# A change to a kernel

A Trainium2 kernel in raw Bass. Each change is traced through the code before it is run; then its result is given, and at the end why.

## The inputs

From the reference program:

~~~python
kernel_name = 'mk_xattn_ffn_d2_seqx_r4_788ec7'
~~~

The reference program's inputs, by name, type and shape:

~~~text
x: float32 [32, 128, 512]
ctx_2048: float32 [32, 128, 512]
L0_xattn_w: float32 [512]
L0_xattn_u: float32 [512]
L0_ffn_Wa: float32 [512, 1536]
L0_ffn_Wp: float32 [512, 512]
L0_ffn_w_std: float32 [16]
L0_ffn_w_rec: float32 [16]
L1_xattn_Wi: float32 [1536, 16]
L1_xattn_bi: float32 [16]
L1_xattn_Wf: float32 [1536, 16]
L1_xattn_bf: float32 [16]
L1_xattn_ln_scale: float32 [512]
L1_ffn_gate_w: float32 [512, 32]
L1_ffn_w_gate: float32 [32, 512, 192]
L1_ffn_w_up: float32 [32, 512, 192]
L1_ffn_w_down: float32 [32, 192, 512]
~~~

## The kernel

This version passes the check below. Parts that the changes do not touch are left out, as marked.

~~~python
from contextlib import ExitStack
import concourse.bass as bass
# ... lines 3 to 8 stand in the diff
P = 128
NEG = -1.0e30
# ... lines 11 to 17 stand in the diff
    DH = D // H
    DS = DH - R
    KC = D // P
    E = gate_w.shape[1]
    INTER = w_gate.shape[2]
    I2 = INTER - P
    CAP = 2 * (B * T * 8 // E)
    assert T == P and H == 16 and DH == 32 and KC == 4 and E == 32 and INTER == 192
# ... lines 26 to 40 stand in the diff
            ident = sb("ident", [P, P])
            identb = sb("identb", [P, P], BF16)
            onesf = sb("onesf", [P, P])
            onesb = sb("onesb", [P, P], BF16)
# ... lines 45 to 99 left out
            pr = sb("pr", [P, 4, 4, T])
            pT = sb("pT", [P, 4, 4, T])
            on = sb("on", [P, D])
# ... lines 103 to 136 left out
            hw = sb("hw", [P, D])
            x3 = sb("x3", [P, D])
            zn = sb("zn", [P, D])
            zT = sb("zT", [P, KC, T])
            nmx = sb("nmx", [P, 1])
            er = sb("er", [P, E])
            top = sb("top", [P, 8])
            er2 = sb("er2", [P, E])
            sel = sb("sel", [P, E])
            selb = sb("selb", [P, E], BF16)
            selacc = sb("selacc", [P, E], BF16)
# ... lines 148 to 153 stand in the diff
            const_ready = sem("const_ready")
            tabs_ready = sem("tabs_ready")
            act_step = sem("act_step")
            dve_step = sem("dve_step")
            pool_step = sem("pool_step")
# ... lines 159 to 225 left out
            x3_go = sem("x3_go")
            x3_stored = sem("x3_stored")
# ... lines 228 to 234 stand in the diff
            sel_ready = sem("sel_ready")
# ... lines 236 to 244 stand in the diff
            def _(sp):
                sp.dma_start(wch[:, :], w.rearrange("(k p) -> p k", p=P), allow_slow_non_contiguous=True).then_inc(small_loaded, 16)
# ... lines 247 to 252 left out
                q_end, k_end, v_end, ql_end = H * DS, 2 * H * DS, 2 * H * DS + D, 2 * H * DS + D + H * R
                for k in range(KC):
                    for j, (c0, l0) in enumerate([(0, v_end), (q_end, ql_end)]):
                        sp.dma_start(wqk[:, k, j, :, 0:DS],
                                     wa_v[:, k, c0:c0 + H * DS].rearrange("p (h d) -> p h d", h=H)).then_inc(wa_loaded, 16)
                        sp.dma_start(wraw[:, (2 * k + j) * H * R:(2 * k + j + 1) * H * R],
# ... lines 259 to 264 stand in the diff
                    v_ = W_.rearrange("(j k p) n -> p j k n", j=3, p=P)
                    for k in range(KC):
                        sp.dma_start(wg[:, 0, k, c0:c0 + H], v_[:, 0, k, :]).then_inc(wg_loaded, 16)
                        sp.dma_start(wg[:, 1, k, c0:c0 + H], v_[:, 1, k, :]).then_inc(wg_loaded, 16)
                        sp.dma_start(cm[:, a, 0, k * H:(k + 1) * H], v_[:, 2, k, :]).then_inc(wg_loaded, 16)
# ... lines 270 to 273 left out
                def load(i):
                    sp.wait_ge(x_free, 1)
                    sp.sem_inc(x_free, -1)
                    sp.dma_start(xt[:, :], x[bass.ds(i, 1)].rearrange("a p d -> p (a d)")).then_inc(x_loaded, 16)
                    sp.wait_ge(ct_free, 1)
                    sp.sem_inc(ct_free, -1)
                    sp.dma_start(ct[:, :], ctx_in[bass.ds(i, 1)].rearrange("a p d -> p (a d)")).then_inc(ctx_loaded, 16)
# ... lines 281 to 287 stand in the diff
                sp.wait_ge(x_free, 1)
                sp.sem_inc(x_free, -1)
                sp.wait_ge(ct_free, 1)
                sp.sem_inc(ct_free, -1)
                store(nb - 1)
            @block.gpsimd
            def _(pool):
                pool.memset(wg[:, :, :, :], 0.0).then_inc(masks_ready, 1)
                pool.memset(ident[:, :], 0.0)
                pool.memset(onesf[:, :], 1.0)
                pool.memset(onesb[:, :], 1.0)
# ... lines 299 to 302 left out
                pool.memset(selacc[:, :], 0.0)
                pool.memset(ar[:, :], 0.0)
                pool.memset(ind[:, :, :], 0.0)
                pool.memset(bd[:, :, :, :], 0.0).then_inc(pool_step, 1)
                pool.wait_ge(pool_step, 1)
                pool.sem_inc(pool_step, -1)
                pool.memset(ar[0:H, :], 1.0)
                pool.affine_select(out=ident[:, :], in_=ident[:, :], compare_op=ALU.not_equal, fill=1.0, base=0,
                                   pattern=[[-1, P]], channel_multiplier=1)
                pool.affine_select(out=identb[:, :], in_=zerob[:, 0, :], compare_op=ALU.not_equal, fill=1.0, base=0,
                                   pattern=[[-1, P]], channel_multiplier=1)
                pool.affine_select(out=ustrict[:, :], in_=zerob[:, 0, :], compare_op=ALU.is_ge, fill=1.0, base=0,
                                   pattern=[[-1, P]], channel_multiplier=1)
                pool.affine_select(out=mask_ts[:, :, :], in_=zerob[:, :, :], compare_op=ALU.is_ge, fill=NEG, base=0,
                                   pattern=[[0, 4], [-1, P]], channel_multiplier=1)
                pool.affine_select(out=mask_st[:, :, :], in_=zerob[:, :, :], compare_op=ALU.is_ge, fill=NEG, base=0,
                                   pattern=[[0, 4], [1, P]], channel_multiplier=-1)
                pool.affine_select(out=ind[:, :, :], in_=ind[:, :, :], compare_op=ALU.not_equal, fill=1.0, base=0,
                                   pattern=[[-1, 4], [-4, 4]], channel_multiplier=1).then_inc(pool_step, 1)
                pool.wait_ge(pool_step, 1)
                pool.sem_inc(pool_step, -1)
                pool.affine_select(out=bd[32:32 + H, :, :, :], in_=bd[32:32 + H, :, :, :],
                                   compare_op=ALU.not_equal, fill=1.0, base=0,
                                   pattern=[[-1, 4], [-4, 4], [0, T]], channel_multiplier=1).then_inc(pool_step, 1)
                pool.wait_ge(pool_step, 1)
                pool.sem_inc(pool_step, -1)
                pool.iota(steps[:, :], pattern=[[1, T]], base=0, channel_multiplier=0,
# ... lines 330 to 337 stand in the diff
                    pool.wait_ge(e_ready, 1)
                    pool.sem_inc(e_ready, -1)
                    pool.tensor_tensor(gg[:, :, :], gam[:, :, :], ex[:, :, :], ALU.mult).then_inc(g_ready, 1)
                    pool.tensor_tensor(cc[:, :, :], zc[:, :, :], ex[:, :, :], ALU.mult).then_inc(c_ready, 1)
# ... lines 342 to 349 left out
                def c2():
                    pool.wait_ge(m_ready, 1)
                    pool.sem_inc(m_ready, -1)
                    pool.tensor_tensor(bd[0:H, :, :, :].rearrange("h r c t -> h (r c) t"),
                                       ind[:, :, :].rearrange("h r c -> h (r c)").unsqueeze(2).to_broadcast([H, 16, T]),
                                       ncmx[:, :].unsqueeze(1).to_broadcast([H, 16, T]), ALU.mult).then_inc(bd_ready, 1)
                def c5():
                    pool.wait_ge(hn_ready, 1)
                    pool.sem_inc(hn_ready, -1)
                    pool.tensor_tensor(hw[:, :], hn[:, :, :].rearrange("p h d -> p (h d)"), lnsc[:, :], ALU.mult).then_inc(pool_step, 1)
                    pool.wait_ge(pool_step, 1)
                    pool.sem_inc(pool_step, -1)
# ... lines 362 to 378 stand in the diff
            def _(act):
                act.preload_act_table_set("natural_log_exp_and_others")
# ... lines 381 to 385 left out
                for k in range(KC):
                    act.activation(gam[:, k, :], steps[:, :], ACT.Exp, scale=nwpos[:, k:k + 1])
# ... lines 388 to 391 left out
                act.activation(srl[:, 0:2, :], hs_[:, 0:2, :], ACT.Ln).then_inc(act_step, 1)
                act.wait_ge(act_step, 1)
                act.sem_inc(act_step, -1)
                act.activation(srl[:, 2:4, :], srl[:, 0:2, :], ACT.Exp, scale=0.5).then_inc(srs_ready, 1)
                def rstd_of(n, eps):
                    act.wait_ge((st0, st1, st2, st3)[n], 1)
                    act.sem_inc((st0, st1, st2, st3)[n], -1)
                    act.activation(lnv[n][:, :], mv[n][:, 1:2], ACT.Ln, bias=eps[:, :]).then_inc(act_step, 1)
# ... lines 400 to 454 left out
                def c2():
# ... lines 456 to 470 left out
                    act.activation(efm[:, :], fm[:, :], ACT.Exp, scale=-1.0).then_inc(efm_ready, 1)
# ... lines 472 to 477 left out
                def c5():
# ... lines 479 to 483 left out
                    act.activation(hlv[:, :], hvar[:, :], ACT.Ln, scale=1.0 / DH, bias=eps6[:, :]).then_inc(act_step, 1)
                    act.wait_ge(act_step, 1)
                    act.sem_inc(act_step, -1)
                    act.activation(hrs[:, :], hlv[:, :], ACT.Exp, scale=-0.5).then_inc(hrs_ready, 1)
                def d1(i):
# ... lines 489 to 501 stand in the diff
                a1()
                a2()
# ... lines 504 to 507 left out
                with act.Fori(1, nb) as i:
# ... lines 509 to 516 left out
                    d1(i - 1)
                    a6()
                    a7()
                c1()
                c2()
# ... lines 522 to 529 stand in the diff
                pe.sem_inc(const_ready, -1)
                def turn(bank, src, signal):
                    for c in range(4):
                        m = pe.transpose(ps[:, bank, c * P:(c + 1) * P], src(c), ident[:, :])
                    m.then_inc(signal, 1)
# ... lines 535 to 652 left out
                def d1():
                    pe.wait_ge(zn_ready, 1)
                    pe.sem_inc(zn_ready, -1)
                    turn(6, lambda c: zn[:, c * P:(c + 1) * P], zT_ps)
                    pe.wait_ge(zT_ready, 1)
                    pe.sem_inc(zT_ready, -1)
                    for k in range(KC):
                        m = pe.matmul(ps[:, 7, 0:E], zT[:, k, :], gw[:, k, :], start=(k == 0), stop=(k == KC - 1))
                    m.then_inc(rl_ps, 1)
                    pe.wait_ge(sel_ready, 1)
                    pe.sem_inc(sel_ready, -1)
                    pe.matmul(ps[:, 7, 64:64 + E], ustrict[:, :], selb[:, :], start=True, stop=False)
                    pe.matmul(ps[:, 7, 64:64 + E], onesb[:, :], selacc[:, :], start=False, stop=True).then_inc(pos_ps, 1)
# ... lines 666 to 672 left out
                with pe.Fori(1, nb):
# ... lines 674 to 680 left out
                    d1()
                    a6()
                    a7()
                c1()
                c2()
# ... lines 686 to 691 stand in the diff
                dve.sem_inc(const_ready, -1)
                dve.wait_ge(small_loaded, 64)
# ... lines 694 to 697 left out
                dve.tensor_scalar(nwpos[:, :], wch[:, :], 0.0, -1.0, ALU.max, ALU.mult)
# ... lines 699 to 701 left out
                dve.tensor_tensor(uw[:, :], uch[:, :], wpos[:, :], ALU.add).then_inc(dve_step, 1)
                dve.wait_ge(dve_step, 1)
                dve.sem_inc(dve_step, -1)
                for k in range(KC):
                    dve.tensor_scalar(zc[:, k, :], steps[:, :], nwpos[:, k:k + 1], uw[:, k:k + 1], ALU.mult, ALU.add).then_inc(dve_step, 1)
# ... lines 707 to 748 left out
                for k in range(KC):
                    low = [wraw[:, (2 * k + j) * H * R:(2 * k + j + 1) * H * R].rearrange("p (h d) -> p h d", h=H)
                           for j in range(2)]
                    m_ = srl[:, 1, :].unsqueeze(2).to_broadcast([P, H, R])
# ... lines 753 to 896 left out
                def c5():
# ... lines 898 to 908 left out
                    dve.tensor_scalar(nrm[:, :], nrm2[:, :], 1e-6, None, ALU.add).then_inc(dve_step, 1)
# ... lines 910 to 914 left out
                    dve.tensor_tensor(hh[:, :, :].rearrange("p (b h) d -> p b h d", b=2), raw[:, :, :, 0:DH],
                                      rn[:, :].rearrange("p (b h) -> p b h", b=2).unsqueeze(3).to_broadcast([P, 2, 8, DH]),
                                      ALU.mult).then_inc(dve_step, 1)
                    dve.wait_ge(dve_step, 1)
                    dve.sem_inc(dve_step, -1)
                    dve.tensor_reduce(hmu[:, :], hh[:, :, :], AX.X, ALU.add).then_inc(dve_step, 1)
                    dve.wait_ge(dve_step, 1)
                    dve.sem_inc(dve_step, -1)
                    dve.tensor_scalar(hmu2[:, :], hmu[:, :], 1.0 / DH, None, ALU.mult).then_inc(dve_step, 1)
                    dve.wait_ge(dve_step, 1)
                    dve.sem_inc(dve_step, -1)
                    dve.tensor_tensor(hc[:, :, :], hh[:, :, :], wide(hmu2, DH), ALU.subtract).then_inc(hc_ready, 1)
                    dve.wait_ge(hsq_ready, 1)
                    dve.sem_inc(hsq_ready, -1)
                    dve.tensor_reduce(hvar[:, :], hsq[:, :, :], AX.X, ALU.add).then_inc(hvar_ready, 1)
# ... lines 930 to 939 stand in the diff
                    dve.tensor_reduce(nmx[:, :], ps[:, 7, 0:E], AX.X, ALU.max, negate=True).then_inc(nmx_ready, 1)
                    dve.wait_ge(er_ready, 1)
                    dve.sem_inc(er_ready, -1)
                    dve.max(top[:, :], er[:, :]).then_inc(dve_step, 1)
                    dve.wait_ge(dve_step, 1)
                    dve.sem_inc(dve_step, -1)
                    dve.match_replace(er2[:, :], top[:, :], er[:, :], -1.0).then_inc(dve_step, 1)
                    dve.wait_ge(dve_step, 1)
                    dve.sem_inc(dve_step, -1)
                    dve.tensor_scalar(sel[:, :], er2[:, :], 0.0, None, ALU.is_lt)
                    dve.tensor_scalar(selb[:, :], er2[:, :], 0.0, None, ALU.is_lt).then_inc(sel_ready, 1)
                    dve.tensor_reduce(s8[:, :], top[:, :], AX.X, ALU.add).then_inc(dve_step, 1)
                    dve.wait_ge(dve_step, 1)
                    dve.sem_inc(dve_step, -1)
# ... lines 954 to 976 stand in the diff
                    c3()
                    a3()
# ... lines 979 to 1138 stand in the diff
def kernel(**inputs):
    import numpy as _np
# ... lines 1141 to 1145 left out
    for name in _INS:
        a = _np.ascontiguousarray(inputs[name])
        arrays[f"in_{name}_dram"] = a
        args.append(nc.dram_tensor(f"in_{name}_dram", a.shape, _mybir.dt.from_np(a.dtype), kind="ExternalInput").ap())
    out = nc.dram_tensor("out_0_dram", (32, 128, 512), _mybir.dt.float32, kind="ExternalOutput").ap()
# ... lines 1151 to 1153 left out
~~~

## The check

Each version is built for the chip and then run in the instruction-level simulator with its race detector on. The run must end, and the outputs must be finite and agree with the reference within bounds. A version can fail by a data race, a semaphore race, a deadlock, NaN or inf, wrong values, a read of memory that it has not written, or a refusal by the build. The simulator fills memory that was never written with NaN and refuses most reads of bytes that still belong to an earlier tile. The race detector takes semaphore waits and drains, with what follows from them, as order. Queue order serves between TensorE's matmuls and transposes, except in the row-tile case below; on another engine it does not order a compute instruction's write after an earlier compute instruction's read, whatever the distance. It also counts as data races, when nothing orders them, two engines on one PSUM bank and 32-partition quadrant, reads included; two matmuls from different row tiles of one tiling mode into one bank and quadrant; and two Pool instructions in which different Q7 cores both read or both write the same 16 partitions, the cores being counted from each operand's start partition. A wait on an engine's compute instruction covers its earlier compute instructions. Most reads of SBUF or PSUM bytes last written under another tensor's name are refused, padding included.

## Change 1, to the kernel above

~~~diff
--- before.py
+++ after.py
@@ -3,6 +3,8 @@
 from concourse import mybir
 F32 = mybir.dt.float32
 BF16 = mybir.dt.bfloat16
+F16 = mybir.dt.float16
+U32 = mybir.dt.uint32
 ALU = mybir.AluOpType
 ACT = mybir.ActivationFunctionType
 AX = mybir.AxisListType
@@ -11,7 +13,7 @@
 K_SHIFT = 16.0
 U_CAP = 70.0
 def build(nc, x, ctx_in, w, u, Wa, Wp, w_std, w_rec, Wi, bi, Wf, bf, ln_scale, gate_w, w_gate, w_up,
-          w_down, out, NB=None, NE=None):
+          w_down, out, NB=8, NE=4):
     B, T, D = x.shape
     H = w_std.shape[0]
     R = 8
@@ -26,15 +28,20 @@
     nb, ne = NB or B, NE or E
     THRESH = 0.1
     QSCALE = float(DH) ** -0.5
-    x3_d = nc.dram_tensor("x3_scratch", [B, P, D], F32, kind="Internal").ap()
-    xT_d = nc.dram_tensor("xT_scratch", [P, KC, B * T], F32, kind="Internal").ap()
+    TOK = B * T
+    GROUP = 2 * P
+    SLOTS = E * CAP
+    WSC = 256.0
+    acc_d = nc.dram_tensor("acc_scratch", [TOK + GROUP, D], F32, kind="Internal").ap()
+    z_d = nc.dram_tensor("z_scratch", [TOK + GROUP, D], F32, kind="Internal").ap()
+    slot_d = nc.dram_tensor("slot_scratch", [SLOTS + P, 2], U32, kind="Internal").ap()
     with ExitStack() as whole:
         def sem(name):
             return whole.enter_context(nc.semaphore(name))
         def sbw(name, shape, dt=F32):
             return whole.enter_context(nc.sbuf_tensor(name, shape, dt))
         ps = whole.enter_context(nc.psum_tensor("ps", [P, 8, 512], F32))
-        wc = sbw("wc", [P, B, E])
+        counts = sbw("counts", [P, E], U32)
         with ExitStack() as ctx:
             def sb(name, shape, dt=F32):
                 return ctx.enter_context(nc.sbuf_tensor(name, shape, dt))
@@ -148,6 +155,19 @@
             s8 = sb("s8", [P, 1])
             r8 = sb("r8", [P, 1])
             wsel = sb("wsel", [P, E])
+            slot1 = sb("slot1", [P, E])
+            trash = sb("trash", [P, 1])
+            tok_f = sb("tok_f", [P, 1])
+            kept = sb("kept", [P, E])
+            key = sb("key", [P, E])
+            key2 = sb("key2", [P, E])
+            keys = sb("keys", [P, 8])
+            miss = sb("miss", [P, 8])
+            slots = sb("slots", [P, 8], U32)
+            junk = sb("junk", [P, E])
+            pair = sb("pair", [P, 8, 2], U32)
+            cntf = sb("cntf", [P, E])
+            zero = sb("zero", [P, 2 * D])
             wa_loaded = sem("wa_loaded")
             wg_loaded = sem("wg_loaded")
             small_loaded = sem("small_loaded")
@@ -228,7 +248,12 @@
             zn_ready = sem("zn_ready")
             zT_ps = sem("zT_ps")
             zT_ready = sem("zT_ready")
-            zT_stored = sem("zT_stored")
+            zn_stored = sem("zn_stored")
+            scratch_set = sem("scratch_set")
+            pairs_ready = sem("pairs_ready")
+            pairs_stored = sem("pairs_stored")
+            pairs_free = sem("pairs_free")
+            cnt_ps = sem("cnt_ps")
             rl_ps = sem("rl_ps")
             nmx_ready = sem("nmx_ready")
             er_ready = sem("er_ready")
@@ -236,9 +261,11 @@
             pos_ps = sem("pos_ps")
             wts_scaled = sem("wts_scaled")
             masks_ready = sem("masks_ready")
+            zeros_ready = sem("zeros_ready")
             tab_parts = sem("tab_parts")
             scale_parts = sem("scale_parts")
             srs_ready = sem("srs_ready")
+            blank = pr[:, :, :, :].rearrange("p a b t -> p (a b t)")[:, 0:2 * SLOTS // P].bitcast(U32)
             wraw = dm[:, :, :, :].rearrange("p a b t -> p (a b t)")
             block = ctx.enter_context(nc.Block())
             @block.sync
@@ -259,6 +286,13 @@
                                      wa_v[:, k, l0:l0 + H * R]).then_inc(wa_loaded, 16)
                 sp.dma_start(wv[:, :, :], wa_v[:, :, k_end:v_end]).then_inc(wa_loaded, 16)
                 sp.dma_start(wp[:, :, :], Wp.rearrange("(k p) n -> p k n", p=P)).then_inc(wa_loaded, 16)
+                sp.wait_ge(zeros_ready, 1)
+                sp.sem_inc(zeros_ready, -1)
+                for t_ in (acc_d, z_d):
+                    sp.dma_start(t_[TOK:TOK + GROUP, :].rearrange("(p a) d -> p (a d)", p=P), zero[:, :])\
+                      .then_inc(scratch_set, 16)
+                sp.dma_start(slot_d[0:SLOTS, :].rearrange("(p s) c -> p (s c)", p=P), blank)\
+                  .then_inc(scratch_set, 16)
                 sp.wait_ge(masks_ready, 1)
                 sp.sem_inc(masks_ready, -1)
                 for a, (W_, c0) in enumerate([(Wi, 0), (Wf, 32)]):
@@ -281,7 +315,7 @@
                 def store(i):
                     sp.wait_ge(x3_go, 1)
                     sp.sem_inc(x3_go, -1)
-                    sp.dma_start(x3_d[bass.ds(i, 1)].rearrange("a p d -> p (a d)"), x3[:, :]).then_inc(x3_stored, 16)
+                    sp.dma_start(acc_d[bass.ds(i * P, P), :], x3[:, :]).then_inc(x3_stored, 16)
                 with sp.Fori(1, nb) as i:
                     load(i)
                     store(i - 1)
@@ -330,8 +364,24 @@
                           allow_small_or_imprecise_dtypes=True).then_inc(pool_step, 1)
                 pool.wait_ge(pool_step, 1)
                 pool.sem_inc(pool_step, -1)
+                pool.memset(zero[:, :], 0.0)
+                pool.memset(blank, 0).then_inc(pool_step, 1)
+                pool.wait_ge(pool_step, 1)
+                pool.sem_inc(pool_step, -1)
+                pool.iota(slot1[:, :], pattern=[[CAP, E]], base=1, channel_multiplier=0,
+                          allow_small_or_imprecise_dtypes=True)
+                pool.iota(trash[:, :], pattern=[[1, 1]], base=SLOTS + 1, channel_multiplier=1,
+                          allow_small_or_imprecise_dtypes=True)
+                pool.iota(tok_f[:, :], pattern=[[1, 1]], base=0, channel_multiplier=1,
+                          allow_small_or_imprecise_dtypes=True)
+                pool.iota(blank.bitcast(mybir.dt.int32).rearrange("p (a s c) -> p a s c", s=GROUP, c=2)[:, :, :, 0],
+                          pattern=[[0, SLOTS // P // GROUP], [1, GROUP]], base=TOK, channel_multiplier=0).then_inc(pool_step, 1)
+                pool.wait_ge(pool_step, 1)
+                pool.sem_inc(pool_step, -1)
+                pool.sem_inc(zeros_ready, 1)
                 pool.sem_inc(x3_stored, 16)
-                pool.sem_inc(zT_stored, 16)
+                pool.sem_inc(zn_stored, 16)
+                pool.sem_inc(pairs_free, 1)
                 pool.sem_inc(cd_ctx_free, 1)
                 pool.sem_inc(const_ready, 3)
                 def a3():
@@ -362,17 +412,32 @@
                     pool.wait_ge(x3_stored, 16)
                     pool.sem_inc(x3_stored, -16)
                     pool.tensor_tensor(x3[:, :], x2[:, :], hw[:, :], ALU.add).then_inc(x3_ready, 1)
+                def d1():
+                    pool.wait_ge(pairs_ready, 1)
+                    pool.sem_inc(pairs_ready, -1)
+                    for k in range(8):
+                        pool.indirect_dma_start(out=slot_d[:, :], out_offset=bass.IndirectOffsetOnAxis(ap=slots[:, k:k + 1], axis=0),
+                                                in_=pair[:, k, :], in_offset=None).then_inc(pairs_stored, 16)
                 pool.wait_ge(tabs_ready, 1)
                 pool.sem_inc(tabs_ready, -1)
+                def pairs_done(n):
+                    pool.wait_ge(pairs_stored, n * (16 * 8))
+                    pool.sem_inc(pairs_free, 1)
+                pool.wait_ge(scratch_set, 48)
+                pool.sem_inc(scratch_set, -48)
                 a3()
                 a7()
-                with pool.Fori(1, nb):
+                with pool.Fori(1, nb) as i:
                     c2()
                     a3()
                     c5()
+                    d1()
                     a7()
+                    pairs_done(i)
                 c2()
                 c5()
+                d1()
+                pairs_done(nb)
                 pool.wait_ge(x3_stored, 16)
                 pool.sem_inc(x3_stored, -16)
             @block.scalar
@@ -489,13 +554,8 @@
                     rstd_of(3, eps5)
                     act.wait_ge(zT_ps, 1)
                     act.sem_inc(zT_ps, -1)
-                    act.wait_ge(zT_stored, 16)
-                    act.sem_inc(zT_stored, -16)
-                    act.activation(zT[:, :, :].rearrange("p k t -> p (k t)"), ps[:, 6, :], ACT.Copy).then_inc(act_step, 1)
-                    act.wait_ge(act_step, 1)
-                    act.sem_inc(act_step, -1)
-                    act.sem_inc(zT_ready, 1)
-                    act.dma_start(xT_d[:, :, bass.ds(i * T, T)], zT[:, :, :]).then_inc(zT_stored, 16)
+                    act.activation(zT[:, :, :].rearrange("p k t -> p (k t)"), ps[:, 6, :], ACT.Copy).then_inc(zT_ready, 1)
+                    act.dma_start(z_d[bass.ds(i * P, P), :], zn[:, :]).then_inc(zn_stored, 16)
                     act.wait_ge(nmx_ready, 1)
                     act.sem_inc(nmx_ready, -1)
                     act.activation(er[:, :], ps[:, 7, 0:E], ACT.Exp, bias=nmx[:, :]).then_inc(er_ready, 1)
@@ -522,8 +582,6 @@
                 c3()
                 c5()
                 d1(nb - 1)
-                act.wait_ge(zT_stored, 16)
-                act.sem_inc(zT_stored, -16)
             @block.tensor
             def _(pe):
                 pe.wait_ge(const_ready, 1)
@@ -686,6 +744,9 @@
                 c3()
                 c4()
                 d1()
+                pe.wait_ge(sel_ready, 1)
+                pe.sem_inc(sel_ready, -1)
+                pe.matmul(ps[:, 7, 0:E], onesb[:, :], selacc[:, :], start=True, stop=True).then_inc(cnt_ps, 1)
             @block.vector
             def _(dve):
                 dve.wait_ge(const_ready, 1)
@@ -930,10 +991,12 @@
                     dve.wait_ge(hrs_ready, 1)
                     dve.sem_inc(hrs_ready, -1)
                     dve.tensor_tensor(hn[:, :, :], hc[:, :, :], wide(hrs, DH), ALU.mult).then_inc(hn_ready, 1)
-                def d1(i):
+                def d1():
                     dve.wait_ge(x3_ready, 1)
                     dve.sem_inc(x3_ready, -1)
                     dve.sem_inc(x3_go, 1)
+                    dve.wait_ge(zn_stored, 16)
+                    dve.sem_inc(zn_stored, -16)
                     norm(3, x3[:, :], zn[:, :], zn_ready)
                     dve.wait_ge(rl_ps, 1)
                     dve.sem_inc(rl_ps, -1)
@@ -954,23 +1017,42 @@
                     dve.reciprocal(r8[:, :], s8[:, :]).then_inc(dve_step, 1)
                     dve.wait_ge(dve_step, 1)
                     dve.sem_inc(dve_step, -1)
-                    dve.scalar_tensor_tensor(wsel[:, :], er[:, :], r8[:, :], sel[:, :], ALU.mult, ALU.mult).then_inc(dve_step, 1)
+                    dve.tensor_scalar(wsel[:, :], er[:, :], r8[:, :], 1.0 / WSC, ALU.mult, ALU.mult).then_inc(dve_step, 1)
                     dve.wait_ge(dve_step, 1)
                     dve.sem_inc(dve_step, -1)
                     dve.wait_ge(pos_ps, 1)
                     dve.sem_inc(pos_ps, -1)
-                    dve.scalar_tensor_tensor(wc[:, bass.ds(i, 1), :].rearrange("p a e -> p (a e)"), ps[:, 7, 64:64 + E],
-                                             float(CAP), wsel[:, :], ALU.is_lt, ALU.mult)
-                    dve.tensor_tensor(selacc[:, :], selacc[:, :], selb[:, :], ALU.add).then_inc(dve_step, 1)
-                    dve.wait_ge(dve_step, 1)
-                    dve.sem_inc(dve_step, -1)
+                    dve.scalar_tensor_tensor(kept[:, :], ps[:, 7, 64:64 + E], float(CAP), sel[:, :], ALU.is_lt, ALU.mult)
+                    dve.tensor_tensor(key[:, :], ps[:, 7, 64:64 + E], slot1[:, :], ALU.add).then_inc(dve_step, 1)
+                    dve.wait_ge(dve_step, 1)
+                    dve.sem_inc(dve_step, -1)
+                    dve.tensor_tensor(key2[:, :], key[:, :], kept[:, :], ALU.mult).then_inc(dve_step, 1)
+                    dve.wait_ge(dve_step, 1)
+                    dve.sem_inc(dve_step, -1)
+                    dve.tensor_tensor(selacc[:, :], selacc[:, :], selb[:, :], ALU.add)
+                    dve.max(keys[:, :], key2[:, :]).then_inc(dve_step, 1)
+                    dve.wait_ge(dve_step, 1)
+                    dve.sem_inc(dve_step, -1)
+                    dve.tensor_scalar(miss[:, :], keys[:, :], 0.0, trash[:, :], ALU.is_equal, ALU.mult).then_inc(dve_step, 1)
+                    dve.wait_ge(dve_step, 1)
+                    dve.sem_inc(dve_step, -1)
+                    dve.wait_ge(pairs_free, 1)
+                    dve.sem_inc(pairs_free, -1)
+                    dve.scalar_tensor_tensor(slots[:, :], miss[:, :], -1.0, keys[:, :], ALU.add, ALU.add)
+                    dve.tensor_copy(pair[:, :, 0], tok_f[:, :].to_broadcast([P, 8]))
+                    for k in range(8):
+                        dve.scalar_tensor_tensor(junk[:, :], key2[:, :], keys[:, k:k + 1], wsel[:, :], ALU.is_equal,
+                                                 ALU.mult, accum_out=pair[:, k, 1:2].bitcast(F32)).then_inc(dve_step, 1)
+                        dve.wait_ge(dve_step, 1)
+                        dve.sem_inc(dve_step, -1)
+                    dve.tensor_scalar(tok_f[:, :], tok_f[:, :], float(T), None, ALU.add).then_inc(pairs_ready, 1)
                 a1()
                 a3()
                 a4()
                 a5()
                 a6()
                 a7()
-                with dve.Fori(1, nb) as i:
+                with dve.Fori(1, nb):
                     c1()
                     a1()
                     c2()
@@ -979,160 +1061,291 @@
                     a4()
                     c5()
                     a5()
-                    d1(i - 1)
+                    d1()
                     a6()
                     a7()
                 c1()
                 c2()
                 c3()
                 c5()
-                d1(nb - 1)
+                d1()
+                dve.sem_inc(sel_ready, 1)
+                dve.wait_ge(cnt_ps, 1)
+                dve.sem_inc(cnt_ps, -1)
+                dve.tensor_scalar(cntf[:, :], ps[:, 7, 0:E], float(CAP), None, ALU.min).then_inc(dve_step, 1)
+                dve.wait_ge(dve_step, 1)
+                dve.sem_inc(dve_step, -1)
+                dve.tensor_copy(counts[:, :], cntf[:, :]).then_inc(dve_step, 1)
+                dve.wait_ge(dve_step, 1)
+                dve.sem_inc(dve_step, -1)
+                dve.wait_ge(zn_stored, 16)
+                dve.sem_inc(zn_stored, -16)
+                dve.wait_ge(pairs_free, 1)
+                dve.sem_inc(pairs_free, -1)
         with ExitStack() as ctx:
             def sb(name, shape, dt=F32):
                 return ctx.enter_context(nc.sbuf_tensor(name, shape, dt))
-            TOK = nb * T
-            NG = TOK // 512
-            xT = sb("xT", [P, KC, TOK])
-            acc = sb("acc", [P, nb, D])
-            wgu = sb("wgu", [P, 2, KC, 2 * INTER])
-            wd1 = sb("wd1", [P, 2, D])
-            wd2 = sb("wd2", [I2, 2, D])
-            s1 = sb("s1", [P, 2, 512])
-            s2 = sb("s2", [I2, 2, 512])
-            h1 = sb("h1", [P, 2, 512])
-            h2 = sb("h2", [I2, 2, 512])
-            wcol = sb("wcol", [P, 2, nb])
-            xT_loaded = sem("xT_loaded")
-            acc_loaded = sem("acc_loaded")
-            w_loaded0 = sem("w_loaded0")
-            w_loaded1 = sem("w_loaded1")
+            NGRP = CAP // GROUP
+            ident = sb("ident2", [P, P])
+            zero_i = sb("zero_i", [P, P])
+            wst = sb("wst", [P, KC, 2 * INTER])
+            wdst = sb("wdst", [P, 2, D])
+            wh = sb("wh", [P, 2, KC, 2 * INTER], F16)
+            wl = sb("wl", [P, 2, KC, 2 * INTER], F16)
+            dh = sb("dh", [P, 2, 2, D], F16)
+            dl = sb("dl", [P, 2, 2, D], F16)
+            meta = sb("meta", [P, 2, 2], U32)
+            meta_y = sb("meta_y", [P, 2, 2], U32)
+            xg = sb("xg", [P, 2, D])
+            xh = sb("xh", [P, KC, GROUP], F16)
+            xl = sb("xl", [P, KC, GROUP], F16)
+            s1 = sb("s1", [P, GROUP])
+            s2 = sb("s2", [I2, GROUP])
+            h1 = sb("h1", [P, GROUP])
+            h2 = sb("h2", [I2, GROUP])
+            hh1 = sb("hh1", [P, GROUP], F16)
+            hh2 = sb("hh2", [I2, GROUP], F16)
+            hl1 = sb("hl1", [P, GROUP], F16)
+            hl2 = sb("hl2", [I2, GROUP], F16)
+            y = sb("y", [P, 2, D])
+            w_loaded = sem("w_loaded")
+            w_staged = sem("w_staged")
+            wh_ready0 = sem("wh_ready0")
+            wh_ready1 = sem("wh_ready1")
             w_free0 = sem("w_free0")
             w_free1 = sem("w_free1")
-            gu_ps = sem("gu_ps")
+            meta_loaded = sem("meta_loaded")
+            meta_free = sem("meta_free")
+            meta_ready = sem("meta_ready")
+            rows_landed = sem("rows_landed")
+            rows_ready = sem("rows_ready")
+            rows_free = sem("rows_free")
+            rows_ps = sem("rows_ps")
+            xh_ready = sem("xh_ready")
+            xl_ready = sem("xl_ready")
+            gate2_ps = sem("gate2_ps")
+            gate_ps = sem("gate_ps")
+            up_ps = sem("up_ps")
             s_ready = sem("s_ready")
+            h32_ready = sem("h32_ready")
+            hh_ready = sem("hh_ready")
             h_ready = sem("h_ready")
-            o_ps2 = sem("o_ps2")
-            o_free0 = sem("o_free0")
-            o_free1 = sem("o_free1")
-            wcol_step = sem("wcol_step")
-            experts_done = sem("experts_done")
-            stored = sem("stored")
-            w_loaded = (w_loaded0, w_loaded1)
+            y_ps = sem("y_ps")
+            wy_ready = sem("wy_ready")
+            added = sem("added")
+            copied = sem("copied")
+            set_step = sem("set_step")
+            moe_step = sem("moe_step")
+            id_ready = sem("id_ready")
+            all_added = sem("all_added")
+            wh_ready = (wh_ready0, wh_ready1)
             w_free = (w_free0, w_free1)
-            o_free = (o_free0, o_free1)
             block2 = ctx.enter_context(nc.Block())
+            def pairs_of_experts(eng, expert, first=None):
+                with eng.Fori(0, ne // 2 - 1) as i:
+                    for j in range(2):
+                        expert(2 * i + j, j, True)
+                for j in range(2):
+                    expert(ne - 2 + j, j, j == 0)
+            def groups(eng, e, group):
+                n = eng.value_load(counts[0:1, bass.ds(e, 1)], min_val=0, max_val=CAP)
+                with eng.Fori(0, NGRP) as g:
+                    with eng.If(n > g * GROUP):
+                        group(e, g)
             @block2.sync
             def _(sp):
-                def load(e, j):
+                def load(e):
                     for src, c1_, c2_ in ((w_gate, 0, 2 * P), (w_up, P, 2 * P + I2)):
                         v_ = src[bass.ds(e, 1)].rearrange("a (k p) n -> p (a k) n", p=P)
-                        sp.dma_start(wgu[:, j, :, c1_:c1_ + P], v_[:, :, 0:P]).then_inc(w_loaded[j], 16)
-                        sp.dma_start(wgu[:, j, :, c2_:c2_ + I2], v_[:, :, P:INTER]).then_inc(w_loaded[j], 16)
+                        sp.dma_start(wst[:, :, c1_:c1_ + P], v_[:, :, 0:P]).then_inc(w_loaded, 16)
+                        sp.dma_start(wst[:, :, c2_:c2_ + I2], v_[:, :, P:INTER]).then_inc(w_loaded, 16)
                     v_ = w_down[bass.ds(e, 1)].rearrange("a i d -> (a i) d")
-                    sp.dma_start(wd1[:, j, :], v_[0:P, :]).then_inc(w_loaded[j], 16)
-                    sp.dma_start(wd2[:, j, :], v_[P:INTER, :]).then_inc(w_loaded[j], 16)
-                load(0, 0)
-                for k in range(KC):
-                    sp.dma_start(xT[:, k, :], xT_d[:, k, 0:TOK]).then_inc(xT_loaded, 16)
-                sp.dma_start(acc[:, :, :], x3_d[0:nb].rearrange("b p d -> p b d")).then_inc(acc_loaded, 16)
-                load(1, 1)
-                with sp.Fori(1, ne // 2) as i:
-                    for j in range(2):
-                        sp.wait_ge(w_free[j], 1)
-                        sp.sem_inc(w_free[j], -1)
-                        load(2 * i + j, j)
-                for j in range(2):
-                    sp.wait_ge(w_free[j], 1)
-                    sp.sem_inc(w_free[j], -1)
-                sp.wait_ge(experts_done, 1)
-                sp.sem_inc(experts_done, -1)
-                for g in range(8):
-                    n = nb // 8
-                    sp.dma_start(out[g * n:(g + 1) * n].rearrange("b p d -> p b d"), acc[:, g * n:(g + 1) * n, :])\
-                      .then_inc(stored, 16)
-                sp.wait_ge(stored, 16 * 8)
+                    sp.dma_start(wdst[:, 0, :], v_[0:P, :]).then_inc(w_loaded, 16)
+                    sp.dma_start(wdst[0:I2, 1, :], v_[P:INTER, :]).then_inc(w_loaded, 16)
+                def group(e, g):
+                    sp.wait_ge(meta_free, 1)
+                    sp.sem_inc(meta_free, -1)
+                    sp.dma_start(meta[:, :, :], slot_d[bass.ds(e * CAP + g * GROUP, GROUP), :].rearrange("(h p) c -> p h c", p=P))\
+                      .then_inc(meta_loaded, 16)
+                def expert(e, j, more):
+                    if more:
+                        sp.wait_ge(w_staged, 1)
+                        sp.sem_inc(w_staged, -1)
+                        load(e + 1)
+                    groups(sp, e, group)
+                load(0)
+                pairs_of_experts(sp, expert)
+                sp.wait_ge(w_staged, 1)
+                sp.sem_inc(w_staged, -1)
+                sp.wait_ge(meta_free, 1)
+                sp.sem_inc(meta_free, -1)
+                sp.wait_ge(all_added, 1)
+                sp.sem_inc(all_added, -1)
+                sp.dma_start(out.rearrange("b t d -> (b t) d"), acc_d[0:TOK, :]).then_inc(copied, 16)
+                sp.wait_ge(copied, 16)
             @block2.gpsimd
             def _(pool):
-                pass
+                n_added = pool.alloc_register("n_added")
+                n_rows = pool.alloc_register("n_rows")
+                pool.reg_mov(n_added, 0)
+                pool.reg_mov(n_rows, 0)
+                def split(j):
+                    pool.wait_ge(w_loaded, 96)
+                    pool.sem_inc(w_loaded, -96)
+                    pool.tensor_scalar(wst[:, :, :], wst[:, :, :], WSC, None, ALU.mult).then_inc(pool_step, 1)
+                    pool.wait_ge(pool_step, 1)
+                    pool.sem_inc(pool_step, -1)
+                    pool.tensor_scalar(wdst[:, 0, :], wdst[:, 0, :], WSC, None, ALU.mult).then_inc(pool_step, 1)
+                    pool.wait_ge(pool_step, 1)
+                    pool.sem_inc(pool_step, -1)
+                    pool.tensor_scalar(wdst[0:I2, 1, :], wdst[0:I2, 1, :], WSC, None, ALU.mult).then_inc(pool_step, 1)
+                    pool.wait_ge(pool_step, 1)
+                    pool.sem_inc(pool_step, -1)
+                    pool.tensor_copy(wh[:, j, :, :], wst[:, :, :])
+                    pool.tensor_copy(dh[:, j, 0, :], wdst[:, 0, :])
+                    pool.tensor_copy(dh[0:I2, j, 1, :], wdst[0:I2, 1, :]).then_inc(pool_step, 1)
+                    pool.wait_ge(pool_step, 1)
+                    pool.sem_inc(pool_step, -1)
+                    pool.tensor_tensor(wl[:, j, :, :], wst[:, :, :], wh[:, j, :, :], ALU.subtract)
+                    pool.tensor_tensor(dl[:, j, 0, :], wdst[:, 0, :], dh[:, j, 0, :], ALU.subtract)
+                    pool.tensor_tensor(dl[0:I2, j, 1, :], wdst[0:I2, 1, :], dh[0:I2, j, 1, :], ALU.subtract)\
+                        .then_inc(wh_ready[j], 1)
+                    pool.wait_ge(wh_ready[j], 1)
+                    pool.sem_inc(w_staged, 1)
+                def add_rows():
+                    pool.wait_ge(wy_ready, 1)
+                    pool.sem_inc(wy_ready, -1)
+                    pool.reg_add(n_added, n_added, 32)
+                    for h in range(2):
+                        pool.indirect_dma_start(out=acc_d[:, :], out_offset=bass.IndirectOffsetOnAxis(ap=meta_y[:, h, 0:1], axis=0),
+                                                in_=y[:, h, :], in_offset=None, compute_op=ALU.add).then_inc(added, 16)
+                    pool.wait_ge(added, pool.snap(n_added, min_val=32, max_val=32 * (E * NGRP + 1)))
+                def group(e, g):
+                    pool.wait_ge(meta_loaded, 16)
+                    pool.sem_inc(meta_loaded, -16)
+                    pool.wait_ge(rows_free, 1)
+                    pool.sem_inc(rows_free, -1)
+                    pool.reg_add(n_rows, n_rows, 32)
+                    for h in range(2):
+                        pool.indirect_dma_start(out=xg[:, h, :], out_offset=None, in_=z_d[:, :],
+                                                in_offset=bass.IndirectOffsetOnAxis(ap=meta[:, h, 0:1], axis=0)).then_inc(rows_landed, 16)
+                    add_rows()
+                    pool.wait_ge(rows_landed, pool.snap(n_rows, min_val=32, max_val=32 * E * NGRP))
+                    pool.sem_inc(rows_ready, 1)
+                    pool.tensor_copy(meta_y[:, :, :], meta[:, :, :]).then_inc(set_step, 1)
+                    pool.wait_ge(set_step, 1)
+                    pool.sem_inc(set_step, -1)
+                    pool.sem_inc(meta_ready, 1)
+                    pool.sem_inc(meta_free, 1)
+                def expert(e, j, more):
+                    if more:
+                        pool.wait_ge(w_free[1 - j], 1)
+                        pool.sem_inc(w_free[1 - j], -1)
+                        split(1 - j)
+                    groups(pool, e, group)
+                pool.memset(zero_i[:, :], 0.0)
+                pool.memset(y[:, :, :], 0.0)
+                pool.iota(meta_y[:, :, :].bitcast(mybir.dt.int32), pattern=[[P, 2], [0, 2]], base=TOK, channel_multiplier=1).then_inc(set_step, 1)
+                pool.wait_ge(set_step, 1)
+                pool.sem_inc(set_step, -1)
+                pool.affine_select(out=ident[:, :], in_=zero_i[:, :], compare_op=ALU.not_equal, fill=1.0, base=0,
+                                   pattern=[[-1, P]], channel_multiplier=1).then_inc(id_ready, 1)
+                pool.sem_inc(wy_ready, 1)
+                pool.sem_inc(rows_free, 1)
+                pool.sem_inc(meta_free, 1)
+                pool.sem_inc(w_free[1], 1)
+                split(0)
+                pairs_of_experts(pool, expert)
+                add_rows()
+                pool.sem_inc(all_added, 1)
             @block2.tensor
             def _(pe):
-                def gate_up(g):
-                    j, n, q = g // NG, g % NG, g % 2
-                    for m_ in range(3):
-                        for k in range(KC):
-                            m = pe.matmul(ps[:, 3 * q + m_, :], wgu[:, j, k, m_ * P:(m_ + 1) * P],
-                                          xT[:, k, n * 512:(n + 1) * 512], start=(k == 0), stop=(k == KC - 1))
-                    m.then_inc(gu_ps, 1)
-                def down(g):
-                    j, q = g // NG, g % 2
-                    pe.wait_ge(h_ready, 1)
-                    pe.sem_inc(h_ready, -1)
-                    for t in range(4):
-                        pe.wait_ge(o_free[t % 2], 1)
-                        pe.sem_inc(o_free[t % 2], -1)
-                        pe.matmul(ps[:, 6 + t % 2, :], h1[:, q, t * P:(t + 1) * P], wd1[:, j, :], start=True, stop=False)
-                        pe.matmul(ps[:, 6 + t % 2, :], h2[:, q, t * P:(t + 1) * P], wd2[:, j, :], start=False, stop=True)\
-                          .then_inc(o_ps2, 1)
-                pe.sem_inc(o_free[0], 1)
-                pe.sem_inc(o_free[1], 1)
-                pe.wait_ge(xT_loaded, 16 * KC)
-                pe.sem_inc(xT_loaded, -(16 * KC))
-                with pe.Fori(0, ne // 2):
-                    pe.wait_ge(w_loaded[0], 96)
-                    pe.sem_inc(w_loaded[0], -96)
-                    gate_up(0)
-                    for g in range(2 * NG):
-                        if g == NG - 1:
-                            pe.wait_ge(w_loaded[1], 96)
-                            pe.sem_inc(w_loaded[1], -96)
-                        if g < 2 * NG - 1:
-                            gate_up(g + 1)
-                        down(g)
+                def group_of(j):
+                    def group(e, g):
+                        pe.wait_ge(rows_ready, 1)
+                        pe.sem_inc(rows_ready, -1)
+                        for h in range(2):
+                            for k in range(KC):
+                                m = pe.transpose(ps[:, h, k * P:(k + 1) * P], xg[:, h, k * P:(k + 1) * P], ident[:, :])
+                        m.then_inc(rows_ps, 1)
+                        pe.wait_ge(xl_ready, 1)
+                        pe.sem_inc(xl_ready, -1)
+                        for n, (dst, signal) in enumerate(((ps[:, 3, 0:GROUP], gate2_ps), (ps[:, 2, 0:GROUP], gate_ps),
+                                                           (ps[:, 4, 0:GROUP], up_ps))):
+                            c0 = (2 * P, 0, P)[n]
+                            for k in range(KC):
+                                w_hi, w_lo = wh[:, j, k, c0:c0 + P], wl[:, j, k, c0:c0 + P]
+                                pe.matmul(dst, w_hi, xh[:, k, :], start=(k == 0), stop=False)
+                                pe.matmul(dst, w_hi, xl[:, k, :], start=False, stop=False)
+                                m = pe.matmul(dst, w_lo, xh[:, k, :], start=False, stop=(k == KC - 1))
+                            m.then_inc(signal, 1)
+                        pe.wait_ge(h_ready, 1)
+                        pe.sem_inc(h_ready, -1)
+                        for h in range(2):
+                            o, t = ps[:, 5 + h, :], slice(h * P, h * P + P)
+                            pe.matmul(o, hh1[:, t], dh[:, j, 0, :], start=True, stop=False)
+                            pe.matmul(o, hh1[:, t], dl[:, j, 0, :], start=False, stop=False)
+                            pe.matmul(o, hl1[:, t], dh[:, j, 0, :], start=False, stop=False)
+                            pe.matmul(o, hh2[:, t], dh[0:I2, j, 1, :], start=False, stop=False)
+                            pe.matmul(o, hh2[:, t], dl[0:I2, j, 1, :], start=False, stop=False)
+                            pe.matmul(o, hl2[:, t], dh[0:I2, j, 1, :], start=False, stop=True).then_inc(y_ps, 1)
+                    return group
+                def expert(e, j, more):
+                    pe.wait_ge(wh_ready[j], 1)
+                    pe.sem_inc(wh_ready[j], -1)
+                    groups(pe, e, group_of(j))
+                    pe.drain().then_inc(w_free[j], 1)
+                pe.wait_ge(id_ready, 1)
+                pe.sem_inc(id_ready, -1)
+                pairs_of_experts(pe, expert)
             @block2.scalar
             def _(act):
-                with act.Fori(0, ne // 2):
-                    for g in range(2 * NG):
-                        q = g % 2
-                        act.wait_ge(gu_ps, 1)
-                        act.sem_inc(gu_ps, -1)
-                        act.activation(s1[:, q, :], ps[:, 3 * q, :], ACT.Silu)
-                        act.activation(s2[:, q, :], ps[0:I2, 3 * q + 2, :], ACT.Silu).then_inc(s_ready, 1)
+                def group(e, g):
+                    act.wait_ge(rows_ps, 1)
+                    act.sem_inc(rows_ps, -1)
+                    act.sem_inc(rows_free, 1)
+                    for h in range(2):
+                        a = act.activation(xh[:, :, h * P:(h + 1) * P], ps[:, h, :].rearrange("p (k t) -> p k t", k=KC), ACT.Copy)
+                    a.then_inc(xh_ready, 1)
+                    act.wait_ge(gate2_ps, 1)
+                    act.sem_inc(gate2_ps, -1)
+                    act.activation(s2[:, :], ps[0:I2, 3, 0:GROUP], ACT.Silu, scale=1.0 / WSC)
+                    act.wait_ge(gate_ps, 1)
+                    act.sem_inc(gate_ps, -1)
+                    act.activation(s1[:, :], ps[:, 2, 0:GROUP], ACT.Silu, scale=1.0 / WSC).then_inc(s_ready, 1)
+                    act.wait_ge(h32_ready, 1)
+                    act.sem_inc(h32_ready, -1)
+                    act.activation(hh1[:, :], h1[:, :], ACT.Copy)
+                    act.activation(hh2[:, :], h2[:, :], ACT.Copy).then_inc(hh_ready, 1)
+                    act.wait_ge(meta_ready, 1)
+                    act.sem_inc(meta_ready, -1)
+                    for h in range(2):
+                        act.wait_ge(y_ps, 1)
+                        act.sem_inc(y_ps, -1)
+                        a = act.activation(y[:, h, :], ps[:, 5 + h, :], ACT.Copy, scale=meta_y[:, h, 1:2].bitcast(F32))
+                    a.then_inc(wy_ready, 1)
+                pairs_of_experts(act, lambda e, j, more: groups(act, e, group))
             @block2.vector
             def _(dve):
-                def hidden(g):
-                    q = g % 2
+                def group(e, g):
+                    dve.wait_ge(xh_ready, 1)
+                    dve.sem_inc(xh_ready, -1)
+                    for h in range(2):
+                        a = dve.tensor_tensor(xl[:, :, h * P:(h + 1) * P], ps[:, h, :].rearrange("p (k t) -> p k t", k=KC),
+                                              xh[:, :, h * P:(h + 1) * P], ALU.subtract)
+                    a.then_inc(xl_ready, 1)
                     dve.wait_ge(s_ready, 1)
                     dve.sem_inc(s_ready, -1)
-                    dve.tensor_tensor(h1[:, q, :], s1[:, q, :], ps[:, 3 * q + 1, :], ALU.mult)
-                    dve.tensor_tensor(h2[:, q, :], s2[:, q, :], ps[I2:2 * I2, 3 * q + 2, :], ALU.mult).then_inc(h_ready, 1)
-                def combine(g):
-                    j, n = g // NG, g % NG
-                    for t in range(4):
-                        b = 4 * n + t
-                        dve.wait_ge(o_ps2, 1)
-                        dve.sem_inc(o_ps2, -1)
-                        a = dve.scalar_tensor_tensor(acc[:, b, :], ps[:, 6 + t % 2, :], wcol[:, j, b:b + 1], acc[:, b, :],
-                                                     ALU.mult, ALU.add)
-                        a.then_inc(o_free[t % 2], 1)
-                    if g % NG == NG - 1:
-                        dve.sem_inc(w_free[j], 1)
-                dve.wait_ge(acc_loaded, 16)
-                dve.sem_inc(acc_loaded, -16)
-                with dve.Fori(0, ne // 2) as i:
-                    for j in range(2):
-                        a = dve.tensor_copy(wcol[:, j, :], wc[:, 0:nb, bass.ds(2 * i + j, 1)].rearrange("p b e -> p (b e)"))
-                    a.then_inc(wcol_step, 1)
-                    dve.wait_ge(wcol_step, 1)
-                    dve.sem_inc(wcol_step, -1)
-                    hidden(0)
-                    for g in range(2 * NG):
-                        if g < 2 * NG - 1:
-                            hidden(g + 1)
-                        combine(g)
-                    dve.drain().then_inc(wcol_step, 1)
-                    dve.wait_ge(wcol_step, 1)
-                    dve.sem_inc(wcol_step, -1)
-                dve.drain().then_inc(experts_done, 1)
+                    dve.wait_ge(up_ps, 1)
+                    dve.sem_inc(up_ps, -1)
+                    dve.scalar_tensor_tensor(h1[:, :], ps[:, 4, 0:GROUP], 1.0 / WSC, s1[:, :], ALU.mult, ALU.mult)
+                    dve.scalar_tensor_tensor(h2[:, :], ps[I2:2 * I2, 3, 0:GROUP], 1.0 / WSC, s2[:, :], ALU.mult, ALU.mult)\
+                       .then_inc(h32_ready, 1)
+                    dve.wait_ge(hh_ready, 1)
+                    dve.sem_inc(hh_ready, -1)
+                    dve.tensor_tensor(hl1[:, :], h1[:, :], hh1[:, :], ALU.subtract)
+                    dve.tensor_tensor(hl2[:, :], h2[:, :], hh2[:, :], ALU.subtract).then_inc(h_ready, 1)
+                pairs_of_experts(dve, lambda e, j, more: groups(dve, e, group))
 _INS = ['x', 'ctx_2048', 'L0_xattn_w', 'L0_xattn_u', 'L0_ffn_Wa', 'L0_ffn_Wp', 'L0_ffn_w_std', 'L0_ffn_w_rec',
         'L1_xattn_Wi', 'L1_xattn_bi', 'L1_xattn_Wf', 'L1_xattn_bf', 'L1_xattn_ln_scale', 'L1_ffn_gate_w',
         'L1_ffn_w_gate', 'L1_ffn_w_up', 'L1_ffn_w_down']
~~~

### Trace

1. Hunks in order.
- Dtypes F16 and U32 are added.
- The defaults become `NB=8, NE=4`.
- `x3_d`/`xT_d` give way to `acc_d`, `z_d` and `slot_d`; `wc` gives way to `counts`.
- Routing tiles are added, from `slot1` to `pair` and `zero`, with semaphores `zn_stored`, `scratch_set`, `pairs_*`, `cnt_ps` and `zeros_ready`. `blank` aliases `pr`.
- SP initialises the scratch tensors. Pool builds the iotas, gains `d1`, and scatters pairs.
- Act drops the `zT` store and stores `zn`. PE adds a count matmul in bank 7. DVE computes slots and pairs.
- Phase two is rewritten as gathered experts: fp16 splits, semaphores `w_loaded`, `w_staged`, `wh_ready0/1`, `w_free0/1`, `meta_*` and `rows_*`, and banks 0 to 6.

2. Defaults. `nb, ne = NB or B, NE or E` gives 8 and 4 when the caller passes neither. The call to `build` is left out (lines 1151 to 1153). If it passes no `NB`, phase one stores acc_d rows 0 to 1023, plus the padding rows 4096 to 4351. The last DMA, `sp.dma_start(out..., acc_d[0:TOK, :])`, has TOK = 32*128 = 4096, so rows 1024 to 4095 would be read unwritten. That possible fault stands at the very end of the run.

3. Scratch initialisation. CAP = 2*(4096*8/32) = 2048 and SLOTS = 65536. `blank` takes 1024 of the 2048 words of `pr` per partition, as 512 slots of two words. The iota gives TOK+0 to TOK+255 twice, aligned with groups of 256, so padding rows inside a group are distinct. Pool raises `zeros_ready` only after its own `pool_step` wait. SP issues three DMAs, 48 in all, and `pool.wait_ge(scratch_set, 48)` stands before the first `a3()`. The writer of `pr` is left out, so its order after that wait cannot be read here.

4. Could the early part of phase one deadlock? SP waits on `zeros_ready` after issuing the small and wa loads. Pool reaches its increment without waiting for SP. SP then meets `masks_ready`, raised by the first memset. No cycle appears in the printed lines.

5. `zn` path. `zn_stored` starts at 16. Each DVE `d1` takes 16 before writing `zn`, and Act's store returns 16. After eight trips the final wait takes the last 16. Act issues the store after `zT_ps`, which PE raises after `zn_ready`, so the data is present. Is `zT` safe without its old wait? Act has passed the previous `nmx_ready`, which follows the matmuls that read `zT`.

6. Pairs. DVE takes `pairs_free` (initially 1) before writing `slots` and `pair`. Every `accum_out` is followed by a `dve_step` wait, and the `tok_f` update raises `pairs_ready`. Pool scatters 8 DMAs, 128 counts. On trip i=1 it waits for 128, on i=4 for 512, on i=7 for 896, and the tail waits for 1024. The semaphore is never lowered, so these waits are met only by full completion. The slot arithmetic is position + CAP*e + 1 - 1, and a miss gives SLOTS + p. With 1024 tokens no expert can pass 2048. Were two of one token's picks dropped, two unordered DMAs would write one trash row. With nb = 8 that cannot occur.

7. Final count. `dve.sem_inc(sel_ready, 1)` follows waits that cover the `selacc` add. PE then writes bank 7 and DVE reads after `cnt_ps`. The previous reads of bank 7 were waited through `dve_step`. `counts` is completed before the block ends.

8. Phase two banks. Transposes fill banks 0 and 1. Act reads them and raises `xh_ready`, and only then does DVE read them. The gate's second half is in bank 3, the gate in bank 2, up in bank 4. Act reads bank 3 while PE is on bank 2. DVE reads banks 4 and 3 after both `s_ready` and `up_ps`. Outputs use banks 5 and 6, each read by Act after its own `y_ps`. The next group's PE output waits on `h_ready`, which follows Act's later `s_ready`. No bank is shared at one time.

9. Legality. The `h2` multiply takes one PSUM input and one SBUF input, as the Trainium skill's PSUM page requires of VectorE. Pool's operands are all in SBUF. Phase-two tiles total well under 60 KiB per partition.

10. `meta_y` and `y`. `add_rows` waits on `wy_ready`, issues two accumulates on distinct rows, and waits on the cumulative `added`: 32 for the initial zero add, then 64, and so on. Only then is `meta_y` rewritten and `meta_ready` raised, and Act writes `y` after that. Successive accumulates on one token are therefore serialised. `rows_landed` likewise counts 32 per group.

11. Weight hand-over, by hand. `w_free[1]` is raised, then `split(0)` waits `w_loaded` 96. Its last instruction is `pool.tensor_tensor(dl[0:I2, j, 1, :], ...)` with `.then_inc(wh_ready[j], 1)`. Next come `pool.wait_ge(wh_ready[j], 1)` and `pool.sem_inc(w_staged, 1)`. Who else uses `wh_ready[0]`? PE's `expert` has `pe.wait_ge(wh_ready[j], 1)` and `pe.sem_inc(wh_ready[j], -1)`.

12. For j=0 at expert 0: the value becomes 1 when the subtract completes. PE is already past `id_ready` and is waiting for the same value. Both waits can pass at 1, but PE's -1 follows its own wait only. Does anything make PE hold its decrement until Pool's wait has passed? PE has no wait between the two lines, and `w_staged` goes to SP, never to PE. Nothing orders them.

13. Consequence. If PE lowers the semaphore first, Pool finds 0 and stops. SP then lacks `w_staged` and `rows_ready` never comes. If Pool sees 1 first, the run goes on. Engines run independently by the Trainium skill's architecture page, so either order is allowed. The same two lines recur in `split(1)` on `wh_ready1`, and at every later expert, but there PE's decrement follows its `rows_ready` waits of the expert before, if that expert has rows, and Pool raises `rows_ready` after its own wait. On `wh_ready0` at expert 0 this is a decrement unordered with another engine's wait, present on every schedule as a semaphore race.

14. Other hand-overs. `w_free[j]` is raised by PE's drain and taken by Pool alone. `w_staged` is raised by Pool and taken by SP alone. `meta_free` is taken by SP alone. Only `wh_ready` has two waiting engines with one of them decrementing.

15. Weighing. The `wh_ready` conflict is met at the first weight split of phase two, and the detector should see it whatever the timing. A hang is its possible outcome under one timing. The unwritten rows of step 2 would come at the last DMA and depend on an unseen call. The forecast is a semaphore race on `wh_ready0`, with an unwritten read or a hang as the next likeliest.

Verdict before the run: it fails with a semaphore race (chance of passing: 4 in 100).

### Result

The version failed with a semaphore race.

~~~text
SemaphoreRace: PE (I-2308) decrements semaphore 199:wh_ready0 from 1 to 0 and is not ordered after Pool (I-1992)'s wait for it >= 1, which this update can make false again: on hardware the wait may pass before that, after it, or never.
~~~

## Trying a fix

Steps 11 to 13 found it: PE (I-2308) lowers 199:wh_ready0, unordered with Pool's wait (I-1992) in `split`. Pool needs a private completion wait, then raises both hand-overs; `wh_ready1` is mended likewise. Step 2's partial defaults, likely used by the unseen call, also become full.

~~~diff
--- before.py
+++ after.py
@@ -14,5 +14,5 @@
 U_CAP = 70.0
 def build(nc, x, ctx_in, w, u, Wa, Wp, w_std, w_rec, Wi, bi, Wf, bf, ln_scale, gate_w, w_gate, w_up,
-          w_down, out, NB=8, NE=4):
+          w_down, out, NB=None, NE=None):
     B, T, D = x.shape
     H = w_std.shape[0]
@@ -1210,6 +1210,8 @@
                     pool.tensor_tensor(dl[:, j, 0, :], wdst[:, 0, :], dh[:, j, 0, :], ALU.subtract)
                     pool.tensor_tensor(dl[0:I2, j, 1, :], wdst[0:I2, 1, :], dh[0:I2, j, 1, :], ALU.subtract)\
-                        .then_inc(wh_ready[j], 1)
-                    pool.wait_ge(wh_ready[j], 1)
+                        .then_inc(pool_step, 1)
+                    pool.wait_ge(pool_step, 1)
+                    pool.sem_inc(pool_step, -1)
+                    pool.sem_inc(wh_ready[j], 1)
                     pool.sem_inc(w_staged, 1)
                 def add_rows():
~~~

Only Pool now waits on and lowers `pool_step`, and only PE waits on `wh_ready`, so neither lowering can undo another engine's wait. Both splits use the same lines. The full defaults make 32 batches write all 4096 rows. What may still show is a race among the indirect accumulates or scatters, dropped picks sharing a trash row, or a numerical miss. The printed counts balance, so a pass is more likely than not. Chance of passing: 66 in 100.

The patched version passed the check.

The pass confirms the two edits together: the `pool_step` edit cures the race, since PE alone now waits on `wh_ready`. The `NB=None, NE=None` line takes back part of the change on a guess at the unseen call; no run tested it alone. "The printed counts balance" is false: PE's drains after the last two experts leave one count each on `w_free0` and `w_free1`, and `rows_free` also ends at 1; no later printed wait uses them. The patched version was not run on a chip.

## Why change 1 failed

The deciding rule is the message's: a decrement that can make another engine's wait false must be ordered after that wait. Before the change each half of the weights had `w_loaded[j]`, which SP's loads raised and PE alone waited on and lowered, so no second waiter could miss the count.

A chip could be harmed: the architecture page has the engines running in parallel, joined only by semaphores, so Pool may miss the 1 and hang (not run).

The trace in hindsight. The forecast was right, and by the real cause. Steps 11 and 12 decided it, and they hold: they set Pool's wait beside PE's decrement and found no line ordering the two.

Step 2 rested on the left-out call to `build`. The failing run stopped before the final copy, and the patched version changed the defaults in the same try, so neither run shows whether the call leaves the defaults in force. Step 6's bound of 1024 tokens goes with `nb` = 8. The patched version must have run all 32 batches, since its last DMA reads all 4096 rows and the check passed. With 4096 tokens an expert could pass CAP = 2048, and two dropped picks of one token would share a trash row. The pass reports no race there on the drawn inputs. Step 3 left open the order of the unseen writer of `pr`; the patched version leaves those lines alone and passed. The hang in step 13 is not run.

To carry over. For each decrement of a semaphore, look for every other engine's wait that it can make false again, and check that something orders the decrement after that wait. An engine's wait on its own completion counts as such a wait when another engine lowers the same semaphore.
